# A change to a kernel

A Trainium2 kernel in raw Bass. Each change is traced through the code before it is run; then its result is given, and at the end why.

## The inputs

From the reference program:

~~~python
kernel_name = 'mk_seq_preln_d1_jaxref_r4_2f3dc3'
~~~

The reference program's inputs, by name, type and shape:

~~~text
L0_attn_x: float32 [32, 512, 256]
L0_attn_w1: float32 [256, 256]
L0_attn_w2: float32 [256, 256]
L0_attn_w3: float32 [256, 256]
L0_attn_conv_w: float32 [256, 1, 3]
L0_attn_conv_b: float32 [256]
L0_attn_A_w: float32 [512, 256]
L0_attn_A_b: float32 [512]
L0_attn_B_w: float32 [512, 256]
L0_attn_B_b: float32 [512]
L0_attn_C_w: float32 [256, 512]
L0_attn_C_b: float32 [256]
L0_attn_D_w: float32 [256, 256]
L0_attn_D_b: float32 [256]
L0_attn_dl_w: float32 [512, 256]
L0_attn_dl_b: float32 [512]
L0_ffn_weight: float32 [256, 256]
L0_ffn_ln_gamma: float32 [256]
L0_ffn_ln_beta: float32 [256]
~~~

## The kernel

This version passes the check below. Parts that the changes do not touch are left out, as marked.

~~~python
from contextlib import ExitStack
import numpy as np
import concourse.bass as bass
from concourse import mybir
P = 128
F32 = mybir.dt.float32
F32R = mybir.dt.float32r
ALU = mybir.AluOpType
ACT = mybir.ActivationFunctionType
AX = mybir.AxisListType
LN_EPS = 1e-5
FFN_LN_EPS = 1e-3
# ... lines 13 to 28 left out
def build(nc, x, w1T, w2T, w3T, dlT, AT, BT, CT, DT, ffn_w, columns, gamma_row, beta_row, out):
    B, L, D = x.shape
    H = dlT.shape[1]
    CD = D // P
    HD = H // P
    TT = L // P
    XW = D + 2
# ... lines 36 to 40 left out
    with ExitStack() as ctx:
        def sb(name, shape, dt=F32):
            return ctx.enter_context(nc.sbuf_tensor(name, shape, dt))
        def sem(name):
            return ctx.enter_context(nc.semaphore(name))
        NAMES = [("w1", CD, D), ("dl", CD, H), ("A", CD, H), ("B", CD, H), ("C", HD, D), ("D", CD, D), ("w2", CD, D),
                 ("w3", CD, D)]
        w_hi = {n: sb(f"{n}_hi", [P, k, o], F32R) for n, k, o in NAMES}
        w_lo = {n: sb(f"{n}_lo", [P, k, o], F32R) for n, k, o in NAMES}
        wq = sb("wq", [P, CD, D], F32R)
        ident = sb("ident", [P, P])
        ident_r = sb("ident_r", [P, P], F32R)
        ones = sb("ones", [P, P])
        neg_half = sb("neg_half", [P, TT])
        cols = sb("cols", [P, n_cols])
        cd_b = sb("cd_b", [P, CD])
        g_row = sb("g_row", [P, D])
        b_row = sb("b_row", [P, D])
        hi_run = sb("hi_run", [P, TT, D])
        lo_run = sb("lo_run", [P, TT, D])
        scal = sb("scal", [P, 16])
        x_in = sb("x_in", [P, 2, TT, D])
# ... lines 63 to 69 stand in the diff
        xs = sb("xs", [P, CD, L])
        xs_hi = sb("xs_hi", [P, 2, CD, L], F32R)
        xs_lo = sb("xs_lo", [P, 2, CD, L], F32R)
        temps = sb("temps", [P, 10 * L])
        def temp(k):
            return temps[:, k * 2 * L:(k + 1) * 2 * L].rearrange("p (r l) -> p r l", r=2)
        softp, delta, cumul, gated, hsum = temp(0), temp(1), temp(2), temp(3), temp(4)
        h_hi = sb("h_hi", [P, 2, HD, L], F32R)
        h_lo = sb("h_lo", [P, 2, HD, L], F32R)
        s_buf = sb("s_buf", [P, CD, L])
        s_hi = sb("s_hi", [P, CD, L], F32R)
        s_lo = sb("s_lo", [P, CD, L], F32R)
        gate = sb("gate", [P, CD, L])
        z_buf = sb("z_buf", [P, CD, L])
        z_hi = sb("z_hi", [P, CD, L], F32R)
        z_lo = sb("z_lo", [P, CD, L], F32R)
        x1 = sb("x1", [P, 2, TT, XW])
        x1_stat = sb("x1_stat", [P, TT, 6])
        x1_mv = sb("x1_mv", [P, TT, 2])
        x1_tmp = sb("x1_tmp", [P, 2, TT])
        x1n = sb("x1n", [P, TT, D])
        stage_at, raw = 0, {}
        for name, k, o in NAMES:
            if name == "C":
                raw[name] = x1n[:, :, :].rearrange("p t d -> p (t d)").rearrange("p (k o) -> p k o", k=k)
# ... lines 95 to 98 left out
        raw_ffn = s_buf
        R1 = 4
        x1_in = temps[:, 0:R1 * TT * XW].rearrange("p (r t d) -> p r t d", r=R1, t=TT)
        xn2 = x_in
        xc = [z_buf, gate]
        q_hi, q_lo = xs_hi, xs_lo
        y_out = [xn, x1n]
        hb = ctx.enter_context(nc.psum_tensor("hidden_banks", [P, 6, L], F32))
        mb = ctx.enter_context(nc.psum_tensor("misc_banks", [P, 2, L], F32))
        d_x = [sem(f"d_x{r}") for r in range(2)]
        d_store = [sem(f"d_store{r}") for r in range(2)]
        d_x1 = [sem(f"d_x1_{r}") for r in range(4)]
        d_out = [sem(f"d_out{r}") for r in range(2)]
        d_res = sem("d_res")
# ... lines 113 to 135 stand in the diff
            return cols[:, col_at[name] + m:col_at[name] + m + 1]
        def wait(eng, s, value):
            if isinstance(value, int) and value <= 0:
                return
            eng.wait_ge(s, value)
        def nth(n, r, slots):
            return 16 // slots * (n - r) + 16
        def hold(eng):
            eng.sem_inc(held, 1)
        def run_steps(eng, step):
            for t in range(4):
                step(t, t % 2, t < B, 0 <= t - 1 < B, t >= 2, t >= 3)
            with eng.Fori(2, B // 2 - 1) as i:
                for u in range(2):
                    step(2 * i + u, u, True, True, True, True)
            for t in range(B - 2, B + 2):
                step(t, t % 2, t < B, t - 1 < B, True, True)
        block = ctx.enter_context(nc.Block())
# ... lines 154 to 160 stand in the diff
            for name, _, _ in NAMES:
                sp.dma_start(raw[name], w_dram[name].rearrange("(k p) o -> p k o", p=P)).then_inc(d_w[name], 16)
                if name == "w1":
                    sp.dma_start(cols[:, :], columns).then_inc(d_cols, 16)
                    sp.dma_start(x_in[:, 1, :, :], x_v[1]).then_inc(d_x[1], 16)
            sp.dma_start(raw_ffn[:, :, 0:D], ffn_w.rearrange("(k p) o -> p k o", p=P)).then_inc(d_wf, 16)
            sp.dma_start(g_row[:, :], gamma_row.partition_broadcast(P)).then_inc(d_rows, 16)
            sp.dma_start(b_row[:, :], beta_row.partition_broadcast(P)).then_inc(d_rows, 16)
            def step(t, u, front, hidden, back, back_before):
                if front and not (isinstance(t, int) and t + 2 >= B):
                    load_x(t + 2, u)
                if back:
                    n = t - 2
                    wait(sp, v_x1, 2 * n)
                    sp.dma_start(x_res[:, :, :], x_v[bass.ds(n, 1)].rearrange("o p t d -> (o p) t d")).then_inc(d_res, 16)
                    sp.wait_ge(g_x1stat, n + 1)
                    sp.dma_start(scratch[bass.ds(n, 1)].rearrange("o p f -> (o p) f"),
                                 x1[:, u, :, :].rearrange("p t d -> p (t d)")).then_inc(d_store[u], 16)
# ... lines 179 to 187 left out
            def load_x1(n, r):
                wait(sp, q_fin, 2 * (n - R1) + 2)
                sp.dma_start(x1_in[:, r, :, :].rearrange("p t d -> p (t d)"),
                             scratch[bass.ds(n, 1)].rearrange("o p f -> (o p) f")).then_inc(d_x1[r], 16)
            def store(n, r):
                sp.wait_ge(q_fin, 2 * n + 2)
                sp.dma_start(out_v[bass.ds(n, 1)].rearrange("o p t d -> (o p) t d"), y_out[r][:, :, :]).then_inc(d_out[r], 16)
            sp.wait_ge(g_hlo, HD * B)
            sp.wait_ge(a_hhi, HD * B)
            for r in range(2):
                sp.wait_ge(d_store[r], nth(B - 2 + r, r, 2))
# ... lines 199 to 203 left out
            with sp.Fori(2, B // 4) as i:
# ... lines 205 to 207 left out
            for n in range(B - R1, B):
                store(n, n % 2)
            for r in range(2):
                sp.wait_ge(d_out[r], nth(B - 2 + r, r, 2))
        @block.tensor
        def _(pe):
            def product(bank, name, m, x_hi, x_lo, first=True, last=True):
                kt = w_hi[name].shape[1]
                for k in range(kt):
                    hi = w_hi[name][:, k, m * P:(m + 1) * P]
                    lo = w_lo[name][:, k, m * P:(m + 1) * P]
                    pe.matmul(bank, hi, x_hi[:, k, :], start=(first and k == 0), stop=False)
# ... lines 220 to 260 stand in the diff
                    pe.wait_ge(a_hhi, HD * n + HD)
                    pe.wait_ge(g_hlo, HD * n + HD)
                    if front:
# ... lines 264 to 281 stand in the diff
                    pe.wait_ge(v_xnlo, CD * t + CD)
                    for m in range(CD):
                        if back:
# ... lines 285 to 310 stand in the diff
            pe.wait_ge(v_init, 3)
            run_steps(pe, step)
            pe.wait_ge(v_chain, 1)
            pe.transpose(hb[0:1, 0, 0:P], scal[:, 1:2], ident[:, :]).then_inc(p_small, 1)
            pe.wait_ge(v_chain, 2)
            pe.matmul(hb[:, 1, 0:1], ones[0:1, :], scal[0:1, 2:3], start=True, stop=True).then_inc(p_small, 1)
            def y_bank(r, half):
                return hb[:, 4 + half, :] if r == 0 else mb[:, half, :]
            def transposes(n, r):
                pe.wait_ge(q_norm, n + 1)
                wait(pe, q_evac, CD * (n - 1))
                for c in range(CD):
                    for i in range(TT):
                        done = pe.transpose(hb[:, 2 * r + c, i * P:(i + 1) * P], xn2[:, r, i, c * P:(c + 1) * P], ident[:, :])
                    done.then_inc(q_T, 1)
            def projection(n, r):
                pe.wait_ge(q_lo0, n + 1)
                pe.wait_ge(q_lo1, n + 1)
                wait(pe, q_fin, 2 * (n - 1))
                for i in range(TT):
                    acc = y_bank(r, i // 2)[:, (i % 2) * D:(i % 2 + 1) * D]
                    tok = slice(i * P, (i + 1) * P)
                    for k in range(CD):
                        pe.matmul(acc, q_hi[:, r, k, tok], wq[:, k, :], start=(k == 0), stop=False)
                        done = pe.matmul(acc, q_lo[:, r, k, tok], wq[:, k, :], start=False, stop=(k == CD - 1))
                    if i % 2 == 1:
                        done.then_inc(q_y, 1)
# ... lines 338 to 341 left out
                projection(n, n)
            with pe.Fori(1, B // 2 - 1) as i:
                for u in range(2):
                    transposes(2 * i + u + 1, 1 - u)
                    projection(2 * i + u, u)
            transposes(B - 1, 1)
            projection(B - 2, 0)
            projection(B - 1, 1)
# ... lines 350 to 363 stand in the diff
                act.activation(cumul[:, j % 2, :], cumul[:, j % 2, :], ACT.Exp, scale=-1.0).then_inc(a_decay, 1)
            def hidden_hi(n, r, j):
                act.wait_ge(v_h, HD * n + j + 1)
# ... lines 367 to 419 stand in the diff
                        act.wait_ge(p_w1, CD * t + c + 1)
                        wait(act, v_xslo, CD * t)
                        if first and t == 0:
                            act.wait_ge(d_cols, 16)
                        act.activation(xs[:, c, :], mb[:, c, :], ACT.Identity, scale=col("conv_w1", c),
# ... lines 425 to 452 stand in the diff
                    act.wait_ge(q_T, CD * n + c + 1)
                    wait(act, q_lo1, n - 1)
                    wait(act, q_lo0, n - 1)
                    act.activation(xc[r][:, c, :], hb[:, 2 * r + c, :], ACT.Identity, scale=scal[:, 6 + c:7 + c],
                                   bias=scal[:, 8 + c:9 + c]).then_inc(q_evac, 1)
            def split_hi(n, r):
                wait(act, q_y, 2 * (n - 1))
                for c in range(CD):
# ... lines 461 to 466 left out
            with act.Fori(1, B // 2 - 1) as i:
                for u in range(2):
                    split_hi(2 * i + u, u)
                    evacuate(2 * i + u + 1, 1 - u)
            split_hi(B - 2, 0)
            evacuate(B - 1, 1)
            split_hi(B - 1, 1)
        @block.vector
        def _(dve):
            def raw_f32(ap):
# ... lines 477 to 483 stand in the diff
                dve.wait_ge(v_xstat, 2 * n + 1)
                hold(dve)
# ... lines 486 to 504 stand in the diff
            dve.tensor_copy(ident_r[:, :], ident[:, :]).then_inc(v_init, 1)
            dve.wait_ge(d_wf, 16)
            dve.tensor_reduce(scal[:, 0:1], raw_ffn[:, :, 0:D], AX.XY, ALU.add, apply_absolute_value=True).then_inc(v_init, 1)
            dve.wait_ge(p_small, 1)
            dve.tensor_scalar(scal[:, 3:4], hb[:, 5, 0:1], 1.0 / (D * D), None, ALU.mult).then_inc(v_chain_w, 1)
            dve.wait_ge(v_chain_w, 1)
            dve.tensor_scalar(scal[:, 4:5], scal[:, 3:4], Q_EPS, None, ALU.add).then_inc(v_chain_w, 1)
            dve.wait_ge(v_chain_w, 2)
# ... lines 513 to 515 left out
            dve.tensor_scalar(wf, wf, scal[:, 5:6], ROUND_MAGIC, ALU.mult, ALU.add).then_inc(v_chain_w, 1)
            dve.wait_ge(v_chain_w, 4)
            dve.tensor_scalar(wf, wf, ROUND_MAGIC, 1.0, ALU.subtract, ALU.min).then_inc(v_chain_w, 1)
            dve.wait_ge(v_chain_w, 5)
            dve.tensor_scalar(wq[:, :, :], wf, -1.0, None, ALU.max).then_inc(v_init, 1)
            for k, (name, _, _) in enumerate(NAMES[4:]):
                split_weight(k + 4, name)
            dve.wait_ge(d_cols, 16)
            dve.tensor_tensor(cd_b[:, :], cols[:, col_at["C_b"]:col_at["C_b"] + CD],
                              cols[:, col_at["D_b"]:col_at["D_b"] + CD], ALU.add).then_inc(v_init, 1)
            dve.memset(hi_run[:, :, :], -BIG)
            dve.memset(lo_run[:, :, :], BIG).then_inc(v_init, 1)
            def cap(n, j):
# ... lines 529 to 557 stand in the diff
                    dve.wait_ge(v_init, 5)
                else:
                    dve.wait_ge(v_ext, n)
                dve.tensor_tensor(hi_run[:, :, :], hi_run[:, :, :], x1n[:, :, :], ALU.max)
# ... lines 562 to 600 stand in the diff
                        dve.scalar_tensor_tensor(out=xs[:, c, 1:L], in0=mb[:, c, 0:L - 1], scalar=col("conv_w0", c),
                                                 in1=xs[:, c, 1:L], op0=ALU.mult, op1=ALU.add).then_inc(v_tap, 1)
# ... lines 603 to 619 stand in the diff
                    for half in range(2):
                        dve.wait_ge(p_mix, 2 * n + half + 1)
                        dve.tensor_tensor(x1[:, u, 2 * half:2 * half + 2, 0:D], x_res[:, 2 * half:2 * half + 2, :],
                                          mb[:, half, :].rearrange("p (t d) -> p t d", t=2), ALU.add).then_inc(v_x1, 1)
                    wait(dve, g_x1stat, n)
                    for i in range(TT):
                        if i % 2 == 0:
                            dve.wait_ge(v_x1, 2 * n + i // 2 + 1)
                        done = dve.bn_stats(x1_stat[:, i, :], x1[:, u, i, 0:D])
                    done.then_inc(v_x1st, 1)
                    dve.wait_ge(v_x1st, 2 * n + 1)
                    hold(dve)
                    for i in range(TT):
                        done = dve.bn_aggr(x1_mv[:, i, :], x1_stat[:, i, :])
                    done.then_inc(v_x1st, 1)
            run_steps(dve, step)
            extrema(B - 1)
# ... lines 637 to 641 left out
            dve.wait_ge(v_ext, B)
# ... lines 643 to 662 left out
            def normalise(n, r, r4):
                dve.wait_ge(d_x1[r4], nth(n, r4, 4))
                wait(dve, q_T, CD * (n - 1))
                for i in range(TT):
                    done = dve.tensor_scalar(xn2[:, r, i, :], x1_in[:, r4, i, 0:D], x1_in[:, r4, i, D:D + 1],
# ... lines 668 to 676 left out
            def finish(n, r, r4):
                wait(dve, d_out[r], nth(n - 2, r, 2))
                for half in range(2):
                    dve.wait_ge(q_y, 2 * n + half + 1)
                    src = hb[:, 4 + half, :] if r == 0 else mb[:, half, :]
                    dve.scalar_tensor_tensor(out=y_out[r][:, 2 * half:2 * half + 2, :], in0=src.rearrange("p (t d) -> p t d", t=2),
                                             scalar=scal[:, 13:14], in1=x1_in[:, r4, 2 * half:2 * half + 2, 0:D],
                                             op0=ALU.mult, op1=ALU.add).then_inc(q_fin, 1)
# ... lines 685 to 695 left out
            with dve.Fori(1, B // 4 - 1) as i:
                for u4 in range(4):
                    step2(4 * i + u4, u4 % 2, u4, True, True)
            for t in range(B - 4, B):
                step2(t, t % 2, t % 4, True, t + 1 < B)
            finish(B - 1, 1, 3)
        @block.gpsimd
        def _(pool):
            chain = [0]
            def chained(ins):
                chain[0] += 1
                ins.then_inc(g_chain_0, 1)
                pool.wait_ge(g_chain_0, chain[0])
            chained(pool.memset(ident[:, :], 0.0))
            chained(pool.memset(ones[:, :], 1.0))
# ... lines 711 to 723 stand in the diff
                pool.tensor_scalar(x1_tmp[:, 0, :], x1_mv[:, :, 1], 1.0 + FFN_LN_EPS, LN_EPS * FFN_LN_EPS,
                                   ALU.mult, ALU.add).then_inc(g_x1a, 1)
                pool.tensor_scalar(x1_tmp[:, 1, :], x1_mv[:, :, 0], -1.0, 0.0, ALU.mult, ALU.add).then_inc(g_x1a, 1)
                pool.wait_ge(g_x1a, 2 * n + 2)
                wait(pool, d_store[r], nth(n - 2, r, 2))
                wait(pool, a_x1n, n - 1)
                pool.tensor_tensor(x1[:, r, :, D], x1_tmp[:, 0, :], neg_half[:, :], ALU.pow).then_inc(g_x1b, 1)
                pool.wait_ge(g_x1b, n + 1)
                pool.tensor_tensor(x1[:, r, :, D + 1], x1_tmp[:, 1, :], x1[:, r, :, D], ALU.mult).then_inc(g_x1stat, 1)
            def hidden_lo(n, r, j):
                pool.wait_ge(a_hhi, HD * n + j + 1)
                if j == 0:
# ... lines 736 to 742 stand in the diff
                if back:
# ... lines 744 to 752 stand in the diff
                        pool.wait_ge(a_zhi, CD * n + m + 1)
                        pool.tensor_tensor(z_lo[:, m, :], z_buf[:, m, :], z_hi[:, m, :].bitcast(F32),
                                           ALU.subtract).then_inc(g_zlo, 1)
                if hidden:
                    hidden_lo(t - 1, 1 - u, 2)
                if back:
                    x1_rstd_of(n, u)
            run_steps(pool, step)
            def split_lo(n, r):
                pool.wait_ge(q_hi_s, CD * n + 1)
                pool.tensor_tensor(q_lo[:, r, 0, :], xc[r][:, 0, :], q_hi[:, r, 0, :].bitcast(F32),
                                   ALU.subtract).then_inc(q_lo0, 1)
            with pool.Fori(0, B // 2) as i:
                for u in range(2):
                    split_lo(2 * i + u, u)
def kernel(**inputs):
# ... lines 769 to 771 left out
    D, H = a["attn_w1"].shape[0], a["attn_A_w"].shape[0]
# ... lines 773 to 778 left out
    where, _ = column_layout(D, H)
# ... lines 780 to 791 left out
~~~

## The check

Each version is built for the chip and then run in the instruction-level simulator with its race detector on. The run must end, and the outputs must be finite and agree with the reference within bounds. A version can fail by a data race, a semaphore race, a deadlock, NaN or inf, wrong values, a read of memory that it has not written, or a refusal by the build. The simulator fills memory that was never written with NaN and refuses most reads of bytes that still belong to an earlier tile.

## Change 1, to the kernel above

~~~diff
--- before.py
+++ after.py
@@ -63,7 +63,8 @@
         x_res = sb("x_res", [P, TT, D])
         x_stat = sb("x_stat", [P, TT, 6])
         x_mv = sb("x_mv", [P, TT, 2])
-        x_rstd = sb("x_rstd", [P, TT])
+        x_tmp = sb("x_tmp", [P, 2, TT])
+        x_norm = sb("x_norm", [P, 2, TT])
         xn = sb("xn", [P, TT, D])
         xn_hi = sb("xn_hi", [P, CD, L], F32R)
         xn_lo = sb("xn_lo", [P, CD, L], F32R)
@@ -113,23 +114,23 @@
         d_w = {n: sem(f"d_w_{n}") for n, _, _ in NAMES}
         d_wf, d_cols, d_rows = sem("d_wf"), sem("d_cols"), sem("d_rows")
         g_const = sem("g_const")
-        g_xrstd, g_hlo, g_zlo, g_x1stat, g_chain = (sem(n) for n in ("g_xrstd", "g_hlo", "g_zlo", "g_x1stat", "g_chain"))
+        g_xrstd, g_hlo, g_zlo, g_x1stat = (sem(n) for n in ("g_xrstd", "g_hlo", "g_zlo", "g_x1stat"))
         a_whi = sem("a_whi")
-        a_xnhi, a_tap, a_xs, a_xshi = (sem(n) for n in ("a_xnhi", "a_tap", "a_xs", "a_xshi"))
+        a_xn, a_xnhi, a_tap, a_xs, a_xshi = (sem(n) for n in ("a_xn", "a_xnhi", "a_tap", "a_xs", "a_xshi"))
         a_exp, a_ln, a_decay, a_hhi = (sem(n) for n in ("a_exp", "a_ln", "a_decay", "a_hhi"))
         a_s, a_shi, a_gate, a_zhi, a_x1n = (sem(n) for n in ("a_s", "a_shi", "a_gate", "a_zhi", "a_x1n"))
-        p_xT, p_w1, p_prod, p_ssm, p_gate, p_mix, p_small = (
-            sem(n) for n in ("p_xT", "p_w1", "p_prod", "p_ssm", "p_gate", "p_mix", "p_small"))
+        p_xT, p_w1, p_dl, p_A, p_B, p_ssm, p_gate, p_mix, p_small = (
+            sem(n) for n in ("p_xT", "p_w1", "p_dl", "p_A", "p_B", "p_ssm", "p_gate", "p_mix", "p_small"))
         v_init, v_wlo = sem("v_init"), sem("v_wlo")
-        v_xstat, v_xn, v_xnlo, v_tap, v_conv, v_xslo = (
-            sem(n) for n in ("v_xstat", "v_xn", "v_xnlo", "v_tap", "v_conv", "v_xslo"))
+        v_xstat, v_xnlo, v_tap, v_conv, v_xslo = (
+            sem(n) for n in ("v_xstat", "v_xnlo", "v_tap", "v_conv", "v_xslo"))
         v_cap, v_delta, v_da, v_cum, v_gated, v_h = (
             sem(n) for n in ("v_cap", "v_delta", "v_da", "v_cum", "v_gated", "v_h"))
         v_slo, v_z, v_x1, v_x1st, v_ext, v_chain = (
             sem(n) for n in ("v_slo", "v_z", "v_x1", "v_x1st", "v_ext", "v_chain"))
         held = sem("held")
         v_chain_w, v_chain_g = sem("v_chain_w"), sem("v_chain_g")
-        g_chain_0, g_x1a, g_x1b = sem("g_chain_0"), sem("g_x1a"), sem("g_x1b")
+        g_chain_0, g_xa, g_xb, g_x1a, g_x1b = (sem(n) for n in ("g_chain_0", "g_xa", "g_xb", "g_x1a", "g_x1b"))
         q_norm, q_T, q_evac, q_clip, q_hi_s, q_lo0, q_lo1, q_y, q_fin = (
             sem(n) for n in ("q_norm", "q_T", "q_evac", "q_clip", "q_hi", "q_lo0", "q_lo1", "q_y", "q_fin"))
         def col(name, m):
@@ -154,7 +155,7 @@
         @block.sync
         def _(sp):
             def load_x(n, r):
-                wait(sp, v_xn, n - 1)
+                wait(sp, a_xn, n - 1)
                 sp.dma_start(x_in[:, r, :, :], x_v[bass.ds(n, 1)].rearrange("o p t d -> (o p) t d")).then_inc(d_x[r], 16)
             sp.dma_start(x_in[:, 0, :, :], x_v[0]).then_inc(d_x[0], 16)
             w_dram = {"w1": w1T, "dl": dlT, "A": AT, "B": BT, "C": CT, "D": DT, "w2": w2T, "w3": w3T}
@@ -220,41 +221,28 @@
                     pe.matmul(bank, hi, x_lo[:, k, :], start=False, stop=False)
                     done = pe.matmul(bank, lo, x_hi[:, k, :], start=False, stop=(last and k == kt - 1))
                 return done
-            def hidden_products(n, u, j, which):
+            def hidden_product(n, u, j, k):
                 q = HD * n + j
-                xh, xl = xs_hi[:, 1 - u], xs_lo[:, 1 - u]
-                for k in which:
-                    if k == 0:
-                        if j == 0:
-                            pe.wait_ge(v_xslo, CD * n + CD)
-                        wait(pe, v_delta, q - 1)
-                    elif k == 1:
-                        wait(pe, v_da, q - 1)
-                    else:
-                        wait(pe, v_gated, q - 1)
-                    product(hb[:, 3 * (j % 2) + k, :], ("dl", "A", "B")[k], j, xh, xl).then_inc(p_prod, 1)
-            def step(t, u, front, hidden, back, back_before):
-                first = isinstance(t, int)
-                if hidden:
-                    if first and t == 1:
-                        pe.wait_ge(v_wlo, 4)
-                    hidden_products(t - 1, u, 0, (0, 1, 2))
-                if front:
-                    pe.wait_ge(v_xn, t + 1)
-                    if first and t == 0:
-                        pe.wait_ge(g_const, 1)
-                    if back_before:
-                        pe.wait_ge(v_x1, 2 * (t - 2))
-                    else:
-                        wait(pe, v_conv, CD * t)
-                    for c in range(CD):
-                        for i in range(TT):
-                            done = pe.transpose(mb[:, c, i * P:(i + 1) * P], xn[:, i, c * P:(c + 1) * P], ident[:, :])
-                        done.then_inc(p_xT, 1)
-                if hidden:
-                    hidden_products(t - 1, u, 1, (0, 1, 2))
-                if back:
-                    n = t - 2
+                if (j, k) == (0, 0):
+                    pe.wait_ge(v_xslo, CD * n + CD)
+                wait(pe, (v_delta, v_da, v_gated)[k], q - 1)
+                product(hb[:, 3 * (j % 2) + k, :], ("dl", "A", "B")[k], j, xs_hi[:, 1 - u], xs_lo[:, 1 - u]).then_inc(
+                    (p_dl, p_A, p_B)[k], 1)
+            def transpose_x(t, first, back_before):
+                pe.wait_ge(a_xn, t + 1)
+                if first and t == 0:
+                    pe.wait_ge(g_const, 1)
+                if back_before:
+                    pe.wait_ge(v_x1, 2 * (t - 2))
+                else:
+                    wait(pe, v_conv, CD * t)
+                for c in range(CD):
+                    for i in range(TT):
+                        done = pe.transpose(mb[:, c, i * P:(i + 1) * P], xn[:, i, c * P:(c + 1) * P], ident[:, :])
+                    done.then_inc(p_xT, 1)
+            def ssm_product(t, u, m, first, front):
+                n = t - 2
+                if m == 0:
                     if first and t == 2:
                         pe.wait_ge(v_wlo, len(NAMES))
                         pe.wait_ge(v_init, 1)
@@ -264,18 +252,58 @@
                         pe.wait_ge(v_xnlo, CD * t + CD)
                     else:
                         pe.wait_ge(v_x1, 2 * n)
-                    for m in range(CD):
-                        product(mb[:, m, :], "D", m, xs_hi[:, u], xs_lo[:, u], last=False)
-                        product(mb[:, m, :], "C", m, h_hi[:, u], h_lo[:, u], first=False).then_inc(p_ssm, 1)
-                if hidden:
-                    hidden_products(t - 1, u, 2, (0, 1))
-                if back:
-                    pe.wait_ge(v_slo, CD * n + CD)
+                product(mb[:, m, :], "D", m, xs_hi[:, u], xs_lo[:, u], last=False)
+                product(mb[:, m, :], "C", m, h_hi[:, u], h_lo[:, u], first=False).then_inc(p_ssm, 1)
+            def mix(t, front):
+                n = t - 2
+                pe.wait_ge(a_zhi, CD * n + CD)
+                pe.wait_ge(g_zlo, CD * n + CD)
+                for i in range(TT):
+                    if front and i % 2 == 0:
+                        pe.wait_ge(v_conv, CD * t + i // 2 + 1)
+                    acc = mb[:, i // 2, (i % 2) * D:(i % 2 + 1) * D]
+                    tok = slice(i * P, (i + 1) * P)
+                    for k in range(CD):
+                        pe.matmul(acc, z_hi[:, k, tok], w_hi["w3"][:, k, :], start=(k == 0), stop=False)
+                        pe.matmul(acc, z_hi[:, k, tok], w_lo["w3"][:, k, :], start=False, stop=False)
+                        pe.matmul(acc, z_lo[:, k, tok], w_hi["w3"][:, k, :], start=False, stop=(k == CD - 1))
+                    for k in range(CD):
+                        part = mb[:, i // 2, (i % 2) * D + k * P:(i % 2) * D + (k + 1) * P]
+                        pe.matmul(part, s_hi[:, k, tok], ident_r[:, :], start=False, stop=True, skip_group_check=True)
+                        done = pe.matmul(part, s_lo[:, k, tok], ident_r[:, :], start=False, stop=True,
+                                         skip_group_check=True)
+                    if i % 2 == 1:
+                        done.then_inc(p_mix, 1)
+            def step(t, u, front, hidden, back, back_before):
+                first = isinstance(t, int)
+                n = t - 1
+                if hidden:
+                    if first and t == 1:
+                        pe.wait_ge(v_wlo, 4)
+                    hidden_product(n, u, 0, 0)
+                    hidden_product(n, u, 0, 1)
+                if front:
+                    transpose_x(t, first, back_before)
+                if hidden:
+                    hidden_product(n, u, 1, 0)
+                    hidden_product(n, u, 0, 2)
+                    hidden_product(n, u, 1, 1)
+                if back:
+                    ssm_product(t, u, 0, first, front)
+                if hidden:
+                    hidden_product(n, u, 1, 2)
+                if back:
+                    ssm_product(t, u, 1, first, front)
+                if hidden:
+                    hidden_product(n, u, 2, 0)
+                    hidden_product(n, u, 2, 1)
+                    hidden_product(n, u, 3, 0)
+                if back:
+                    pe.wait_ge(v_slo, CD * (t - 2) + CD)
                     for m in range(CD):
                         product(mb[:, m, :], "w2", m, s_hi, s_lo).then_inc(p_gate, 1)
                 if hidden:
-                    hidden_products(t - 1, u, 2, (2,))
-                    hidden_products(t - 1, u, 3, (0,))
+                    hidden_product(n, u, 2, 2)
                 if front:
                     if first and t == 0:
                         pe.wait_ge(v_wlo, 1)
@@ -285,26 +313,10 @@
                             pe.wait_ge(a_gate, CD * (t - 2) + m + 1)
                         product(mb[:, m, :], "w1", m, xn_hi, xn_lo).then_inc(p_w1, 1)
                 if hidden:
-                    hidden_products(t - 1, u, 3, (1, 2))
-                if back:
-                    pe.wait_ge(a_zhi, CD * n + CD)
-                    pe.wait_ge(g_zlo, CD * n + CD)
-                    for i in range(TT):
-                        if front and i % 2 == 0:
-                            pe.wait_ge(v_conv, CD * t + i // 2 + 1)
-                        acc = mb[:, i // 2, (i % 2) * D:(i % 2 + 1) * D]
-                        tok = slice(i * P, (i + 1) * P)
-                        for k in range(CD):
-                            pe.matmul(acc, z_hi[:, k, tok], w_hi["w3"][:, k, :], start=(k == 0), stop=False)
-                            pe.matmul(acc, z_hi[:, k, tok], w_lo["w3"][:, k, :], start=False, stop=False)
-                            pe.matmul(acc, z_lo[:, k, tok], w_hi["w3"][:, k, :], start=False, stop=(k == CD - 1))
-                        for k in range(CD):
-                            part = mb[:, i // 2, (i % 2) * D + k * P:(i % 2) * D + (k + 1) * P]
-                            pe.matmul(part, s_hi[:, k, tok], ident_r[:, :], start=False, stop=True, skip_group_check=True)
-                            done = pe.matmul(part, s_lo[:, k, tok], ident_r[:, :], start=False, stop=True,
-                                             skip_group_check=True)
-                        if i % 2 == 1:
-                            done.then_inc(p_mix, 1)
+                    hidden_product(n, u, 3, 1)
+                    hidden_product(n, u, 3, 2)
+                if back:
+                    mix(t, front)
             pe.wait_ge(v_init, 2)
             pe.wait_ge(g_const, 1)
             pe.matmul(hb[:, 5, 0:1], ones[:, :], scal[:, 0:1], start=True, stop=True).then_inc(p_small, 1)
@@ -350,14 +362,16 @@
         @block.scalar
         def _(act):
             act.preload_act_table_set(EXP_LN_TABLE)
-            for name, _, _ in NAMES:
+            def split_hi_of(name):
                 act.wait_ge(d_w[name], 16)
                 act.activation(w_hi[name][:, :, :], raw[name], ACT.Copy).then_inc(a_whi, 1)
-            def hidden_in(n, j):
+            split_hi_of(NAMES[0][0])
+            def exp_u(n, j):
                 q = HD * n + j
-                act.wait_ge(p_prod, 3 * q + 1)
+                act.wait_ge(p_dl, q + 1)
                 act.activation(softp[:, j % 2, :], hb[:, 3 * (j % 2), :], ACT.Exp, bias=col("dl_b", j)).then_inc(a_exp, 1)
-                act.wait_ge(v_cap, q + 1)
+            def ln_1p(n, j):
+                act.wait_ge(v_cap, HD * n + j + 1)
                 act.activation(softp[:, j % 2, :], softp[:, j % 2, :], ACT.Ln, bias=1.0).then_inc(a_ln, 1)
             def decay(n, j):
                 act.wait_ge(v_cum, HD * n + j + 1)
@@ -367,53 +381,74 @@
                 if j == 0:
                     wait(act, p_ssm, CD * (n - 1))
                 act.activation(h_hi[:, r, j, :], hsum[:, j % 2, :], ACT.Copy).then_inc(a_hhi, 1)
+            def normalise_x(n, r):
+                act.wait_ge(g_xrstd, n + 1)
+                wait(act, p_xT, CD * n)
+                for i in range(TT):
+                    done = act.activation(xn[:, i, :], x_in[:, r, i, :], ACT.Identity, scale=x_norm[:, 0, i:i + 1],
+                                          bias=x_norm[:, 1, i:i + 1])
+                done.then_inc(a_xn, 1)
+            def normalise_x1(n, r):
+                act.wait_ge(g_x1stat, n + 1)
+                wait(act, v_ext, n)
+                for i in range(TT):
+                    done = act.activation(x1n[:, i, :], x1[:, r, i, 0:D], ACT.Identity,
+                                          scale=x1[:, r, i, D:D + 1], bias=x1[:, r, i, D + 1:D + 2])
+                done.then_inc(a_x1n, 1)
+            def ssm_out(n, m, first):
+                act.wait_ge(p_ssm, CD * n + m + 1)
+                wait(act, p_mix, 2 * n)
+                if first:
+                    act.wait_ge(v_init, 4)
+                act.activation(s_hi[:, m, :], mb[:, m, :], ACT.Identity, bias=cd_b[:, m:m + 1]).then_inc(a_shi, 1)
+                act.activation(s_buf[:, m, :], mb[:, m, :], ACT.Identity, bias=cd_b[:, m:m + 1]).then_inc(a_s, 1)
+            normalise_x(0, 0)
+            for k, (name, _, _) in enumerate(NAMES):
+                if k > 0:
+                    split_hi_of(name)
             def step(t, u, front, hidden, back, back_before):
                 first = isinstance(t, int)
+                n = t - 1
                 if hidden:
                     if first and t == 1:
                         act.wait_ge(v_wlo, len(NAMES))
-                    hidden_in(t - 1, 0)
+                    exp_u(n, 0)
                 if back:
                     hidden_hi(t - 2, u, HD - 1)
+                if hidden:
+                    ln_1p(n, 0)
                 if front:
                     for c in range(CD):
                         act.wait_ge(p_xT, CD * t + c + 1)
                         wait(act, p_w1, CD * t)
                         act.activation(xn_hi[:, c, :], mb[:, c, :], ACT.Copy).then_inc(a_xnhi, 1)
                 if hidden:
-                    decay(t - 1, 0)
+                    exp_u(n, 1)
+                    decay(n, 0)
+                    ln_1p(n, 1)
                 if back_before:
-                    n = t - 3
-                    act.wait_ge(g_x1stat, n + 1)
-                    if first and t == 3:
-                        act.wait_ge(v_wlo, len(NAMES))
-                    wait(act, v_ext, n)
-                    for i in range(TT):
-                        done = act.activation(x1n[:, i, :], x1[:, 1 - u, i, 0:D], ACT.Identity,
-                                              scale=x1[:, 1 - u, i, D:D + 1], bias=x1[:, 1 - u, i, D + 1:D + 2])
-                    done.then_inc(a_x1n, 1)
-                if hidden:
-                    hidden_in(t - 1, 1)
-                    hidden_hi(t - 1, 1 - u, 0)
-                    decay(t - 1, 1)
-                if back:
-                    n = t - 2
-                    for m in range(CD):
-                        act.wait_ge(p_ssm, CD * n + m + 1)
-                        wait(act, p_mix, 2 * n)
-                        if first and t == 2:
-                            act.wait_ge(v_init, 4)
-                        act.activation(s_buf[:, m, :], mb[:, m, :], ACT.Identity, bias=cd_b[:, m:m + 1]).then_inc(a_s, 1)
-                        act.activation(s_hi[:, m, :], mb[:, m, :], ACT.Identity, bias=cd_b[:, m:m + 1]).then_inc(a_shi, 1)
-                if hidden:
-                    hidden_in(t - 1, 2)
-                    hidden_hi(t - 1, 1 - u, 1)
-                    decay(t - 1, 2)
+                    normalise_x1(t - 3, 1 - u)
+                if hidden:
+                    hidden_hi(n, 1 - u, 0)
+                    decay(n, 1)
+                if back:
+                    ssm_out(t - 2, 0, first and t == 2)
+                if front and not (first and t + 1 >= B):
+                    normalise_x(t + 1, 1 - u)
+                if back:
+                    ssm_out(t - 2, 1, False)
+                if hidden:
+                    exp_u(n, 2)
+                    ln_1p(n, 2)
+                    hidden_hi(n, 1 - u, 1)
+                    exp_u(n, 3)
+                    ln_1p(n, 3)
+                    decay(n, 2)
                 if front or back:
                     act.preload_act_table_set(SILU_TABLE)
                 if back:
                     for m in range(CD):
-                        act.wait_ge(p_gate, CD * n + m + 1)
+                        act.wait_ge(p_gate, CD * (t - 2) + m + 1)
                         act.activation(gate[:, m, :], mb[:, m, :], ACT.Silu).then_inc(a_gate, 1)
                 if front:
                     for c in range(CD):
@@ -425,28 +460,23 @@
                                        bias=col("conv_b", c)).then_inc(a_tap, 1)
                 if back:
                     for m in range(CD):
-                        act.wait_ge(v_z, CD * n + m + 1)
+                        act.wait_ge(v_z, CD * (t - 2) + m + 1)
                         act.activation(z_hi[:, m, :], z_buf[:, m, :], ACT.Copy).then_inc(a_zhi, 1)
                 if front:
                     for c in range(CD):
                         act.wait_ge(v_conv, CD * t + c + 1)
                         act.activation(xs[:, c, :], xs[:, c, :], ACT.Silu).then_inc(a_xs, 1)
+                    for c in range(CD):
                         act.wait_ge(a_xs, CD * t + c + 1)
                         wait(act, p_ssm, CD * (t - 1))
                         act.activation(xs_hi[:, u, c, :], xs[:, c, :], ACT.Copy).then_inc(a_xshi, 1)
                 if front or back:
                     act.preload_act_table_set(EXP_LN_TABLE)
                 if hidden:
-                    hidden_in(t - 1, 3)
-                    hidden_hi(t - 1, 1 - u, 2)
-                    decay(t - 1, 3)
+                    hidden_hi(n, 1 - u, 2)
+                    decay(n, 3)
             run_steps(act, step)
-            act.wait_ge(g_x1stat, B)
-            act.wait_ge(v_ext, B - 1)
-            for i in range(TT):
-                done = act.activation(x1n[:, i, :], x1[:, 1, i, 0:D], ACT.Identity,
-                                      scale=x1[:, 1, i, D:D + 1], bias=x1[:, 1, i, D + 1:D + 2])
-            done.then_inc(a_x1n, 1)
+            normalise_x1(B - 1, 1)
             act.wait_ge(v_chain, 4)
             def evacuate(n, r):
                 for c in range(CD):
@@ -477,7 +507,7 @@
                 return ap.bitcast(F32)
             def x_statistics(n, r):
                 dve.wait_ge(d_x[r], nth(n, r, 2))
-                wait(dve, v_xn, n)
+                wait(dve, g_xrstd, n)
                 for i in range(TT):
                     done = dve.bn_stats(x_stat[:, i, :], x_in[:, r, i, :])
                 done.then_inc(v_xstat, 1)
@@ -486,19 +516,11 @@
                 for i in range(TT):
                     done = dve.bn_aggr(x_mv[:, i, :], x_stat[:, i, :])
                 done.then_inc(v_xstat, 1)
-            def x_normalise(n, r):
-                dve.wait_ge(g_xrstd, n + 1)
-                wait(dve, p_xT, CD * n)
-                for i in range(TT):
-                    done = dve.tensor_scalar(xn[:, i, :], x_in[:, r, i, :], x_mv[:, i, 0:1], x_rstd[:, i:i + 1],
-                                             ALU.subtract, ALU.mult)
-                done.then_inc(v_xn, 1)
             x_statistics(0, 0)
             def split_weight(k, name):
                 dve.wait_ge(a_whi, k + 1)
                 dve.tensor_tensor(w_lo[name][:, :, :], raw[name], raw_f32(w_hi[name][:, :, :]), ALU.subtract).then_inc(v_wlo, 1)
             split_weight(0, "w1")
-            x_normalise(0, 0)
             for k, (name, _, _) in enumerate(NAMES[1:4]):
                 split_weight(k + 1, name)
             dve.wait_ge(g_const, 1)
@@ -529,29 +551,36 @@
                 q = HD * n + j
                 dve.wait_ge(a_exp, q + 1)
                 dve.tensor_scalar(softp[:, j % 2, :], softp[:, j % 2, :], EXP_CAP, None, ALU.min).then_inc(v_cap, 1)
-            def decay_exponent(n, j):
+            def delta_of(n, j):
                 q = HD * n + j
                 dve.wait_ge(a_ln, q + 1)
                 dve.scalar_tensor_tensor(out=delta[:, j % 2, :], in0=hb[:, 3 * (j % 2), :], scalar=col("dl_b", j),
                                          in1=softp[:, j % 2, :], op0=ALU.add, op1=ALU.max).then_inc(v_delta, 1)
-                dve.wait_ge(p_prod, 3 * q + 2)
+            def delta_A(n, j):
+                q = HD * n + j
+                dve.wait_ge(p_A, q + 1)
                 dve.wait_ge(v_delta, q + 1)
                 dve.scalar_tensor_tensor(out=delta[:, j % 2, :], in0=hb[:, 3 * (j % 2) + 1, :], scalar=col("A_b", j),
                                          in1=delta[:, j % 2, :], op0=ALU.add, op1=ALU.mult).then_inc(v_da, 1)
-                dve.wait_ge(v_da, q + 1)
+            def decay_sum(n, j):
+                dve.wait_ge(v_da, HD * n + j + 1)
                 dve.tensor_tensor_scan(out=cumul[:, j % 2, :], data0=delta[:, j % 2, :], data1=delta[:, j % 2, :],
                                        initial=0.0, op0=ALU.add, op1=ALU.bypass).then_inc(v_cum, 1)
-            def hidden_state(n, j):
+            def gated_B(n, j):
                 q = HD * n + j
-                dve.wait_ge(p_prod, 3 * q + 3)
+                dve.wait_ge(p_B, q + 1)
                 dve.wait_ge(a_decay, q + 1)
                 wait(dve, a_hhi, q - 1)
                 wait(dve, g_hlo, q - 1)
                 dve.scalar_tensor_tensor(out=gated[:, j % 2, :], in0=hb[:, 3 * (j % 2) + 2, :], scalar=col("B_b", j),
                                          in1=cumul[:, j % 2, :], op0=ALU.add, op1=ALU.mult).then_inc(v_gated, 1)
-                dve.wait_ge(v_gated, q + 1)
+            def hidden_state(n, j):
+                dve.wait_ge(v_gated, HD * n + j + 1)
                 dve.tensor_tensor_scan(out=hsum[:, j % 2, :], data0=gated[:, j % 2, :], data1=gated[:, j % 2, :],
                                        initial=0.0, op0=ALU.add, op1=ALU.bypass).then_inc(v_h, 1)
+            def split_s(n, m):
+                dve.wait_ge(a_s, CD * n + m + 1)
+                dve.tensor_tensor(s_lo[:, m, :], s_buf[:, m, :], raw_f32(s_hi[:, m, :]), ALU.subtract).then_inc(v_slo, 1)
             def extrema(n):
                 dve.wait_ge(a_x1n, n + 1)
                 if isinstance(n, int) and n == 0:
@@ -562,39 +591,56 @@
                 dve.tensor_tensor(lo_run[:, :, :], lo_run[:, :, :], x1n[:, :, :], ALU.min).then_inc(v_ext, 1)
             def step(t, u, front, hidden, back, back_before):
                 last = isinstance(t, int) and t + 1 >= B
-                if hidden:
-                    cap(t - 1, 0)
+                n = t - 1
+                if back:
+                    gated_B(t - 2, HD - 1)
+                if hidden:
+                    cap(n, 0)
                 if back:
                     hidden_state(t - 2, HD - 1)
                 if hidden:
-                    decay_exponent(t - 1, 0)
+                    delta_of(n, 0)
                 if front:
                     for c in range(CD):
                         dve.wait_ge(a_xnhi, CD * t + c + 1)
+                        if c == 1 and hidden:
+                            delta_A(n, 0)
                         dve.tensor_tensor(xn_lo[:, c, :], mb[:, c, :], raw_f32(xn_hi[:, c, :]), ALU.subtract).then_inc(v_xnlo, 1)
-                if hidden:
-                    cap(t - 1, 1)
-                    hidden_state(t - 1, 0)
-                    decay_exponent(t - 1, 1)
+                elif hidden:
+                    delta_A(n, 0)
+                if hidden:
+                    cap(n, 1)
+                    decay_sum(n, 0)
+                    delta_of(n, 1)
+                    gated_B(n, 0)
+                    delta_A(n, 1)
+                    hidden_state(n, 0)
+                    decay_sum(n, 1)
+                if front and not last:
+                    x_statistics(t + 1, 1 - u)
+                if back:
+                    split_s(t - 2, 0)
                 if back_before:
                     extrema(t - 3)
                 if back:
-                    n = t - 2
+                    split_s(t - 2, 1)
+                if hidden:
+                    cap(n, 2)
+                    gated_B(n, 1)
+                    delta_of(n, 2)
+                    hidden_state(n, 1)
+                    delta_A(n, 2)
+                    cap(n, 3)
+                    decay_sum(n, 2)
+                if back:
                     for m in range(CD):
-                        dve.wait_ge(a_shi, CD * n + m + 1)
-                        dve.tensor_tensor(s_lo[:, m, :], s_buf[:, m, :], raw_f32(s_hi[:, m, :]), ALU.subtract).then_inc(v_slo, 1)
-                if hidden:
-                    cap(t - 1, 2)
-                    hidden_state(t - 1, 1)
-                    decay_exponent(t - 1, 2)
-                if front and not last:
-                    x_statistics(t + 1, 1 - u)
-                if back:
-                    for m in range(CD):
-                        dve.wait_ge(a_gate, CD * n + m + 1)
-                        wait(dve, g_zlo, CD * n)
-                        wait(dve, a_zhi, CD * n)
+                        dve.wait_ge(a_gate, CD * (t - 2) + m + 1)
+                        dve.wait_ge(a_s, CD * (t - 2) + m + 1)
+                        wait(dve, g_zlo, CD * (t - 2))
+                        wait(dve, a_zhi, CD * (t - 2))
                         dve.tensor_tensor(z_buf[:, m, :], gate[:, m, :], s_buf[:, m, :], ALU.mult).then_inc(v_z, 1)
+                if hidden:
+                    delta_of(n, 3)
                 if front:
                     for c in range(CD):
                         dve.wait_ge(a_tap, CD * t + c + 1)
@@ -603,17 +649,18 @@
                         dve.wait_ge(v_tap, CD * t + c + 1)
                         dve.scalar_tensor_tensor(out=xs[:, c, 0:L - 1], in0=mb[:, c, 1:L], scalar=col("conv_w2", c),
                                                  in1=xs[:, c, 0:L - 1], op0=ALU.mult, op1=ALU.add).then_inc(v_conv, 1)
+                if hidden:
+                    delta_A(n, 3)
+                    gated_B(n, 2)
+                    decay_sum(n, 3)
+                    hidden_state(n, 2)
+                if front:
                     for c in range(CD):
                         dve.wait_ge(a_xshi, CD * t + c + 1)
                         dve.tensor_tensor(xs_lo[:, u, c, :], xs[:, c, :], raw_f32(xs_hi[:, u, c, :]),
                                           ALU.subtract).then_inc(v_xslo, 1)
-                if hidden:
-                    cap(t - 1, 3)
-                    hidden_state(t - 1, 2)
-                    decay_exponent(t - 1, 3)
-                if front and not last:
-                    x_normalise(t + 1, 1 - u)
-                if back:
+                if back:
+                    n = t - 2
                     dve.wait_ge(d_res, 16 * n + 16)
                     wait(dve, d_store[u], nth(n - 2, u, 2))
                     wait(dve, a_x1n, n - 1)
@@ -711,13 +758,16 @@
             chained(pool.memset(neg_half[:, :], -0.5))
             pool.affine_select(out=ident[:, :], in_=ident[:, :], compare_op=ALU.not_equal, fill=1.0, base=0,
                                pattern=[[-1, P]], channel_multiplier=1).then_inc(g_const, 1)
-            def x_rstd_of(n):
+            def x_norm_of(n):
                 pool.wait_ge(v_xstat, 2 * n + 2)
-                wait(pool, v_xn, n)
+                wait(pool, a_xn, n)
                 hold(pool)
-                pool.tensor_scalar(x_rstd[:, :], x_mv[:, :, 1], LN_EPS, None, ALU.add).then_inc(g_chain, 1)
-                pool.wait_ge(g_chain, n + 1)
-                pool.tensor_tensor(x_rstd[:, :], x_rstd[:, :], neg_half[:, :], ALU.pow).then_inc(g_xrstd, 1)
+                pool.tensor_scalar(x_tmp[:, 0, :], x_mv[:, :, 1], LN_EPS, None, ALU.add).then_inc(g_xa, 1)
+                pool.tensor_scalar(x_tmp[:, 1, :], x_mv[:, :, 0], -1.0, 0.0, ALU.mult, ALU.add).then_inc(g_xa, 1)
+                pool.wait_ge(g_xa, 2 * n + 2)
+                pool.tensor_tensor(x_norm[:, 0, :], x_tmp[:, 0, :], neg_half[:, :], ALU.pow).then_inc(g_xb, 1)
+                pool.wait_ge(g_xb, n + 1)
+                pool.tensor_tensor(x_norm[:, 1, :], x_tmp[:, 1, :], x_norm[:, 0, :], ALU.mult).then_inc(g_xrstd, 1)
             def x1_rstd_of(n, r):
                 pool.wait_ge(v_x1st, 2 * n + 2)
                 hold(pool)
@@ -736,7 +786,7 @@
                     wait(pool, p_ssm, CD * (n - 1))
                 pool.tensor_tensor(h_lo[:, r, j, :], hsum[:, j % 2, :], h_hi[:, r, j, :].bitcast(F32),
                                    ALU.subtract).then_inc(g_hlo, 1)
-            x_rstd_of(0)
+            x_norm_of(0)
             def step(t, u, front, hidden, back, back_before):
                 last = isinstance(t, int) and t + 1 >= B
                 n = t - 2
@@ -744,9 +794,10 @@
                     hidden_lo(n, u, HD - 1)
                 if hidden:
                     hidden_lo(t - 1, 1 - u, 0)
+                if front and not last:
+                    x_norm_of(t + 1)
+                if hidden:
                     hidden_lo(t - 1, 1 - u, 1)
-                if front and not last:
-                    x_rstd_of(t + 1)
                 if back:
                     wait(pool, p_mix, 2 * n)
                     for m in range(CD):
~~~

### Trace

1. The hunks in order.
 - SBUF: `x_rstd` becomes `x_tmp` and `x_norm`, each `[P, 2, TT]`.
 - Semaphores: `v_xn`, `p_prod` and `g_chain` go; `a_xn`, `p_dl`, `p_A`, `p_B`, `g_xa` and `g_xb` come.
 - SP: `load_x` waits on `a_xn`.
 - PE: per-bank `hidden_product`, with `transpose_x`, `ssm_product` and `mix` interleaved anew.
 - ACT: takes over normalising x, splits `hidden_in` into `exp_u` and `ln_1p`, and writes `s_hi` before `s_buf`.
 - DVE: the hidden chain becomes `delta_of`, `delta_A`, `decay_sum`, `gated_B` and `hidden_state`, reordered; `split_s` waits `a_s`.
 - Pool: `x_norm_of` makes rstd and -mean*rstd, and moves before `hidden_lo(.., 1)`.

2. Space. 16 bytes per partition become 64, so growth is 48. Semaphores grow by three. With L=512, D=256, H=512 (HD=4, as the indices suggest) the buffers come to about 198 KiB against the 208 KiB usable that the Trainium skill's SBUF page gives. Closed.

3. New buffers. Who writes `x_norm` before ACT reads it? `x_norm_of(n)` writes both halves of `x_tmp` (`g_xa` +2), waits `2 * n + 2`, writes `x_norm[:, 0]`, waits `g_xb` n+1, writes `x_norm[:, 1]` and increments `g_xrstd`; `normalise_x` waits `g_xrstd` n+1. Reuse: `wait(pool, a_xn, n)` holds the overwrite until item n-1 is normalised, which also puts the previous `x_tmp` reads behind it. `x_mv` is now read only by Pool, and `wait(dve, g_xrstd, n)` in `x_statistics` covers that. Identity with `[P,1]` scale and bias is a normal ACTIVATE form.

4. `xn` and `x_in`. `normalise_x(t+1)` waits `p_xT` CD*(t+1), so the transposes of item t have read `xn`. `load_x(t+2, u)` waits `a_xn` t+1, which means item t is normalised; its statistics precede that through `v_xstat` and `g_xrstd`. Slot `1 - u` has the parity of t+1. For t=0, `normalise_x(0, 0)` runs after the w1 split, and Pool's `x_norm_of(0)` needs only `x_statistics(0, 0)`, which DVE issues first. No loop arises there.

5. `normalise_x1` lost the t==3 wait on `v_wlo`. Does `x1n`, which stages raw C, get overwritten early? ACT already waited `v_wlo, len(NAMES)` at t=1 on the same in-order queue, so the removed wait was covered.

6. hb banks. `hidden_product(q, k)` waits `(v_delta, v_da, v_gated)[k] >= q - 1`, so q-2 has left that bank. Bank dl is read by `exp_u` and then `delta_of`, and `v_delta` follows both. The B bank of j=1 is bank 5, used by the preamble's sum: the first B1 comes after `v_xslo` >= 2, which DVE raises only after its preamble. `softp` reuse rides on `p_dl`, since PE waited `v_delta`.

7. Temp slots under the new DVE order: gated3', cap0, hs3', delta_of0, delta_A0, cap1, sum0, delta_of1, gated0, delta_A1, hs0, sum1, cap2, gated1, delta_of2, hs1, delta_A2, cap3, sum2, delta_of3, delta_A3, gated2, sum3, hs2.
 - `delta[0]`: delta_of2 follows sum0, and gated1's `a_decay` wait proves it done.
 - `cumul[0]`: sum2 follows gated0, whose completion hs0 waited.
 - `cumul[1]`: next step's sum1 follows gated3', which hs3' waited.
 - `gated[0]`: gated2 waits `a_hhi >= q-1`, hence hs0.
 - `hsum`: the `a_hhi` and `g_hlo` waits moved into `gated_B`, ahead of the scan.
 Each read after write keeps its own semaphore. Closed.

8. mb banks at a middle step, b=t-2. Transposes wait `v_x1` 2(t-2); `ssm_product(.., 0)` waits `v_xnlo` CD*t+CD, after both readers of both banks. w2 waits `v_slo`. Does `split_s`, waiting `a_s` instead of `a_shi`, leave an ACT read of the bank open? The `s_hi` activation is issued first and `s_buf` second with `a_s`; ACT is a strict FIFO per the Trainium skill's PSUM page, so `a_s` covers both reads and both buffers. w1 waits `a_gate`; mix waits `v_conv`. Without front, `v_x1` and `a_zhi` serve. The two s buffers are reused behind `p_mix` 2n, and `raw_ffn` behind `v_init` 4 at the first call.

9. Deadlock, middle step. PE: dl0, A0, T, dl1, B0, A1, ssm0, B1, ssm1, dl2, A2, dl3, w2, B2, w1, A3, B3, mix. ACT: exp0, hi3', ln0, xnhi, exp1, decay0, ln1, x1n, hi0, decay1, s0, xnorm, s1, exp2, ln2, hi1, exp3, ln3, decay2, gate, tap, zhi, xs, hi2, decay3.
 - cap0 needs exp0, hs3' feeds hi3', ln0 needs cap0: consistent.
 - xnlo needs only the transposes, which need last step's work.
 - cap1 needs exp1, issued before decay0; sum0 then feeds decay0; delta_of1 needs ln1, after decay0; gated0 needs B0, which needs gated2'.
 - ssm0 needs hi3' and lo3', both early. B1 needs gated3', at the step's start.
 - DVE's statistics precede `split_s`, and Pool's `x_norm_of` needs only lo0 before it, so `normalise_x` between s0 and s1 is fed.
 - exp3 needs dl3, which needs delta_of1; ln3 needs cap3, after delta_A2 with A2. decay2 needs sum2.
 - z needs gate, which needs w2 from both splits, done. delta_of3 needs ln3. Taps need w1, behind B2 (gated0) and the gates.
 - delta_A3 needs A3 after w1; gated2 needs decay2 and B2; hi2 comes at ACT's end, Pool's lo2 after z_lo.
 No wait points forward.

10. Edges. t=0: only front; `x_norm_of(1)` and `normalise_x(1)` are fed. t=1: back parts absent, waits of q-1 <= 0 skipped. t=2: `transpose_x` waits `v_conv` 4. t=B-1: statistics, Pool and ACT all stop by the same `t + 1 >= B`. t=B: `elif hidden` supplies `delta_A(n, 0)`. t=B+1: back only; `gated_B(B-1, 3)` has last step's decay. Final `normalise_x1(B - 1, 1)` waits `g_x1stat` B and `v_ext` B-1.

11. Phase two reuses `x_in` and `xn`, now touched by ACT. DVE waits `v_ext` B, hence the last `a_x1n`, later on ACT than every `normalise_x`. Numerically x*rstd - mean*rstd is the same expression as for x1. Left-out lines hold no changed code.

12. Forecast: no fault found. The riskiest new access is ACT's overwrite of `xn` and Pool's of `x_norm` one step ahead, closed by `wait(act, p_xT, CD * n)` and `wait(pool, a_xn, n)`. The remaining risk is in a dense reordering over five queues.

Verdict before the run: it passes the check (chance of passing: 88 in 100).

### Result

The version passed the check.

## Why change 1 passed

A near version deadlocked:

~~~text
DeadlockException: Deadlock detected!
simulate(): machine quiescent with 19 timeline(s) still parked — deadlock:
  Core 0: ACT waits for PL, PL waits for ACT.
  The program has branches, so an instruction said to be still to come may never run.
  Core 0: ACT is stuck at I-2254 (EventSemaphore, just before kernel.py:388): g_xrstd (Sem123) is 2 and must be >= 3. PL I-4556 (TensorTensor, kernel.py:770) would add 1, but comes 5 instructions after I-4547, where PL is stuck; 5 more instructions would add to it.
  Core 0: PL is stuck at I-4547 (TensorTensor, kernel.py:787): a_hhi (Sem136) is 1 and must be >= 2. A
~~~

From that version to this one:

~~~diff
--- before.py
+++ after.py
@@ -795,7 +795,8 @@
                 if hidden:
                     hidden_lo(t - 1, 1 - u, 0)
-                    hidden_lo(t - 1, 1 - u, 1)
                 if front and not last:
                     x_norm_of(t + 1)
+                if hidden:
+                    hidden_lo(t - 1, 1 - u, 1)
                 if back:
                     wait(pool, p_mix, 2 * n)
~~~

The place where the near version broke is Pool's order inside a step. On ACT, `normalise_x(t + 1, 1 - u)` waits `g_xrstd`, and `hidden_hi(n, 1 - u, 1)` is issued only after it. So nothing that needs that second `a_hhi` may stand on Pool ahead of `x_norm_of(t + 1)`, which raises `g_xrstd`. This version keeps that order: `hidden_lo(t - 1, 1 - u, 0)`, then `x_norm_of(t + 1)`, then `hidden_lo(t - 1, 1 - u, 1)`.

The near version put `hidden_lo(t - 1, 1 - u, 1)` first. Its message matches t=1, n=0. ACT is parked on `g_xrstd` "is 2 and must be >= 3", the wait of `normalise_x(2, ...)`. Pool is parked on `a_hhi` "is 1 and must be >= 2", the wait of `hidden_lo(0, ..., 1)`. The missing `g_xrstd` increment, I-4556, comes "5 instructions after I-4547, where PL is stuck". The second `a_hhi` increment stands behind ACT's own wait. Each engine holds the other's increment.

The rule comes from the code and the message: an in-order engine must issue what another engine awaits before its own wait on work queued behind that engine's wait. In the passing order `x_norm_of(t + 1)` needs `v_xstat`, and DVE issues those statistics before `split_s`, so the wait of `normalise_x` can be met.

The trace in hindsight. Step 9 decided it: its ACT order with "xnorm" before "hi1", and Pool's normalisation fed before `hidden_lo` 1. Its words "needs only lo0 before it" are false: in a middle step `hidden_lo(n, u, HD - 1)` stands there too, so two; hi3' is early, so the conclusion stands. Its "xnlo needs only the transposes" is false too: DVE also waits `a_xnhi`, which ACT raises behind `ln_1p(n, 0)`, and `delta_A(n, 0)` stands before the second `xn_lo`; both are fed by early work of the step, so that order also holds.

Step 12 named `xn` and `x_norm` as riskiest; the near version broke at Pool's order. Step 11 speaks of left-out lines; the staging of the raw weights there was not traced. The result settles the deadlock doubt.

To carry over. When a producer is moved to feed an earlier wait on another in-order engine, list what stands ahead of it on its own queue and check that none of those waits needs an increment issued after the consumer's wait.
